# Moving the per-batch sums transpose to the at_ps[0] bank early in each step, with the matching reordering of the sums copy, the DRAM spread and the reloads

A Trainium2 kernel in raw Bass, reviewed for correctness before it was run.

## The reference

~~~python
import numpy as np
import jax
import jax.numpy as jnp
def _softmax(x, axis=-1):
    return jax.nn.softmax(x, axis=axis)
def _gelu(x):
    return jax.nn.gelu(x, approximate=True)
def _silu(x):
    return jax.nn.silu(x)
def _sigmoid(x):
    return jax.nn.sigmoid(x)
def _layernorm(x, axis=-1, eps=1e-05):
    m = jnp.mean(x, axis=axis, keepdims=True)
    v = jnp.var(x, axis=axis, keepdims=True)
    return (x - m) / jnp.sqrt(v + eps)
def _scatter_add(tgt, idx, src, axis=0):
    return tgt.at[idx].add(src)
def _segment_sum(src, seg, n):
    return jax.ops.segment_sum(src, seg, n)
kernel_name = 'mk_adj_preln_d1_adj_r2_6c73da'
def setup_inputs(seed: int=0):
    np.random.seed(seed)
    _w = jnp.asarray
    def _rec_inputs():
        import jax
        import jax.numpy as jnp
        _gk = jax.random.key(seed)
        x = -0.0005207 + 1.001 * jax.random.normal(jax.random.fold_in(_gk, 1), (16, 512, 128), jnp.float32)
        _a = jax.random.bernoulli(jax.random.fold_in(_gk, 2), 0.03125, (16, 512, 512))
        _a = jnp.logical_or(_a, jnp.swapaxes(_a, -1, -2))
        _a = jnp.logical_or(_a, jnp.eye(512, dtype=bool))
        _af = _a.astype(jnp.float32)
        _af = _af * jax.random.uniform(jax.random.fold_in(_gk, 3), (16, 512, 512), jnp.float32, 0.05, 1)
        adj = _af
        return (x, adj)
    x, adj = _rec_inputs()
    def _L0_gnn_setup():
        import jax, jax.numpy as jnp
        import numpy as np
        B, N, F = (8, 512, 128)
        OUT, REL = (128, 16)
        NADJ = 7
        key = jax.random.key(seed)
        k0, k1, k2, k3, k4 = jax.random.split(key, 5)
        features = jax.random.normal(k0, (B, N, F), dtype=jnp.float32)
        A1 = jax.random.uniform(k1, (B, N, N), dtype=jnp.float32)
        A2 = jax.random.uniform(k2, (B, N, N), dtype=jnp.float32)
        W = jax.random.normal(k3, (NADJ, F + REL, OUT), dtype=jnp.float32) * 0.05
        W_edges = jnp.ones((NADJ, REL), dtype=jnp.float32)
        b = jax.random.uniform(k4, (N, OUT), dtype=jnp.float32, minval=-0.05, maxval=0.05)
        return {'features': features, 'A1': A1, 'A2': A2, 'W': W, 'W_edges': W_edges, 'b': b}
    _L0_gnn_all = _L0_gnn_setup()
    _L0_gnn_in = {k: v for k, v in _L0_gnn_all.items() if k in ('W', 'W_edges', 'b')}
    del _L0_gnn_all
    return {'x': x, 'adj': adj, 'L0_gnn_W': _L0_gnn_in['W'], 'L0_gnn_W_edges': _L0_gnn_in['W_edges'], 'L0_gnn_b': _L0_gnn_in['b']}
def reference(x, adj, L0_gnn_W, L0_gnn_W_edges, L0_gnn_b):
    import jax
    import jax.numpy as jnp
    def _L0_gnn_ref(features, A1, A2, W, W_edges, b):
        import jax, jax.numpy as jnp
        import numpy as np
        B, N, F = (8, 512, 128)
        OUT, REL = (128, 16)
        NADJ = 7
        eye = jnp.zeros_like(A1) + jnp.eye(N, dtype=A1.dtype)
        shifted = jnp.roll(eye, 1, axis=0)
        A_fwd = [A1, A2, shifted]
        A_list = A_fwd + [jnp.swapaxes(a, 1, 2) for a in A_fwd]
        A_list.append(eye)
        A = jnp.stack(A_list, axis=0)
        HW = jnp.einsum('bnf,rfo->rbno', features, W[:, :F]) + jnp.einsum('rd,rdo->ro', W_edges, W[:, F:])[:, None, None, :]
        AHW = jnp.einsum('rbnm,rbmo->rbno', A, HW)
        out = jnp.max(AHW, axis=0) + b
        return out
    h = jnp.maximum(_layernorm(x, axis=-1), 0.0)
    x = x + _L0_gnn_ref(h, adj, adj, L0_gnn_W, L0_gnn_W_edges, L0_gnn_b)
    return x
_drawn_inputs = setup_inputs
def setup_inputs(seed=0):
    import zlib
    import numpy as np
    out = dict(_drawn_inputs(seed))
    spreads = {'L0_gnn_W_edges': (1.0, 0.2)}
    factors = {'L0_gnn_b': 8.0}
    for name, (base, spread) in spreads.items():
        noise = np.random.default_rng([zlib.crc32(name.encode()), seed]).standard_normal(out[name].shape)
        drawn = base * np.exp(spread * noise) if base else spread * noise
        out[name] = jnp.asarray(drawn.astype(out[name].dtype))
    for name, factor in factors.items():
        out[name] = (out[name] * factor).astype(out[name].dtype)
    return out
~~~

## The kernel before

This version passed the check below.

Parts that the change does not touch are left out, as marked.

~~~python
from contextlib import ExitStack
import concourse.bass as bass
from concourse import mybir
def gnn_layer(nc, x, adj, W, W_edges, bias, out):
    fp32 = mybir.dt.float32
    fp32r = mybir.dt.float32r
    ALU = mybir.AluOpType
    ACT = mybir.ActivationFunctionType
    B, N, F = x.shape
    R, FE, O = W.shape
    REL = FE - F
    P = 128
    C = N // P
    EPS = 1e-5
    W_DVE = R // 2
    WARM = 8
    FWD, BWD, EYE = (0, 1), (3, 4), (2, 5, 6)
    ORDER = (*EYE, *FWD, *BWD)
    BANK = {EYE[0]: 0, EYE[1]: 1, FWD[0]: 2, FWD[1]: 0, BWD[0]: 2, BWD[1]: 0, EYE[2]: 1}
    SUMS_BANK = 1
    S = 2 * C
    Q = 32
    G = P // Q
    PAIRS = B // 2
    HALF = N // 2
    ctx = ExitStack()
    with ctx:
        def sb(name, shape, dt=fp32):
            return ctx.enter_context(nc.sbuf_tensor(name, shape, dt))
        def bank(name):
            return ctx.enter_context(nc.psum_tensor(name, [P, N], fp32))
        def sem(name):
            return ctx.enter_context(nc.semaphore(name))
        def pair(make, name, *args):
            return [make(f"{name}{q}", *args) for q in range(2)]
        ident = sb("ident", [P, P])
        minus_half, eps, minus_one = (sb(s, [P, C]) for s in ("minus_half", "eps", "minus_one"))
        w_sb = sb("w_sb", [P, R, O])
        w_hi = sb("w_hi", [P, R, O], fp32r)
        w_lo = sb("w_lo", [P, R, O], fp32r)
        we_sb = sb("we_sb", [R * REL, O])
        wedge = sb("wedge", [R * REL, 1])
        own_relation = sb("own_relation", [R * REL, R])
        wedge_cols = sb("wedge_cols", [R * REL, R])
        c_col = sb("c_col", [P, R])
        bias_sb = sb("bias_sb", [P, N])
        warm = sb("warm", [P, N], fp32r)
        a_sb = pair(sb, "a_sb", [P, C, N])
# ... lines 49 to 68 left out
        sums = pair(sb, "sums", [P, 2, C])
        sum_rows = pair(sb, "sum_rows", [S, P])
        sum_all = pair(sb, "sum_all", [P, 2, N])
        fwd_hi = sb("fwd_hi", [P, N], fp32r)
# ... lines 73 to 77 left out
        o_sb = pair(sb, "o_sb", [P, N])
        at_ps = pair(bank, "at_ps")
        turn_ps = bank("turn_ps")
        fwd_ps = bank("fwd_ps")
        bwd_ps = bank("bwd_ps")
        rel_ps = [bank(f"rel_ps{i}") for i in range(3)]
        sums_dram = [nc.dram_tensor(f"sums_dram{q}", [S, P], fp32, kind="Internal").ap() for q in range(2)]
        def is_batch(b, n):
            return isinstance(b, int) and b == n
        def at_from(b, i):
            if i == C - 1 and not is_batch(b, 0):
                return at_last
            return rel_ps[i] if isinstance(b, int) and b == 0 and i < 2 else at_ps[i % 2]
        w_loaded, we_loaded, wedge_loaded, bias_loaded = (
            sem(s) for s in ("w_loaded", "we_loaded", "wedge_loaded", "bias_loaded"))
        a_loaded = [[sem(f"a_loaded{q}_{j}") for j in range(C)] for q in range(2)]
        x_loaded, xp_loaded = pair(sem, "x_loaded"), sem("xp_loaded")
        a_blocks_loaded, first_turned = sem("a_blocks_loaded"), sem("first_turned")
        out_stored = pair(sem, "out_stored")
        sums_stored, sums_spread = pair(sem, "sums_stored"), pair(sem, "sums_spread")
        ident_zeroed, ident_ready, consts_ready = sem("ident_zeroed"), sem("ident_ready"), sem("consts_ready")
        warm_zeroed = sem("warm_zeroed")
# ... lines 100 to 110 left out
        at_hi_ready = [sem(f"at_hi_ready{i}") for i in range(C)]
        at_lo_ready = [sem(f"at_lo_ready{i}") for i in range(C)]
        sums_turned, sum_rows_ready = sem("sums_turned"), sem("sum_rows_ready")
        xb_ready = sem("xb_ready")
        fwd_done, fwd_hi_ready, fwd_lo_ready = sem("fwd_done"), sem("fwd_hi_ready"), sem("fwd_lo_ready")
        bwd_done, bwd_hi_ready, bwd_lo_ready = sem("bwd_done"), sem("bwd_hi_ready"), sem("bwd_lo_ready")
        filled = {r: sem(f"filled{r}") for r in (*FWD, *BWD)}
        rel_done = [sem(f"rel_done{r}") for r in range(R)]
        joined = [sem(f"joined{r}") for r in range(R)]
        best_turned, out_ready = sem("best_turned"), sem("out_ready")
        half_filled, half_done, half_joined, half_stored = (
            sem(s) for s in ("half_filled", "half_done", "half_joined", "half_stored"))
        half_turned, half_out_ready = pair(sem, "half_turned"), pair(sem, "half_out_ready")
        def wait(eng, semaphore, count):
            if not isinstance(count, int) or count > 0:
                eng.wait_ge(semaphore, count)
        def after(k, q):
            return (k, 1) if q == 0 else (k + 1, 0)
        def before(k, q):
            return (k, 0) if q == 1 else (k - 1, 1)
        def rel_bank(b, r):
            return rel_ps[2] if isinstance(b, int) and b == 0 and r == EYE[1] else rel_ps[BANK[r]]
        def later_batches(eng, step):
            step(0, 1, 2)
# ... lines 135 to 150 left out
        def _(sp):
            def load_x(k, q):
                sp.dma_start(x_sb[q][:], x[2 * k + q, :, :].rearrange("(j p) f -> p j f", p=P)).then_inc(x_loaded[q], 16)
            def load_by_blocks(to, nodes, loaded):
                for g in range(G):
                    sp.dma_start(to[g * Q:(g + 1) * Q, :].rearrange("n (c f) -> n c f", f=Q),
                                 by_blocks(nodes)[g]).then_inc(loaded, 16)
            def store_by_blocks(nodes, held, stored):
                for g in range(G):
                    sp.dma_start(by_blocks(nodes)[g],
                                 held[g * Q:(g + 1) * Q, :].rearrange("n (c f) -> n c f", f=Q)).then_inc(stored, 16)
            def load_a(k, q, j):
                sp.dma_start(a_sb[q][:, j, :], adj[2 * k + q, j * P:(j + 1) * P, :]).then_inc(a_loaded[q][j], 16)
            def reload_x(k, q):
                sp.wait_ge(h_ready, 2 * k + q + 1)
                load_x(k + 1, q)
            def load_xp(k, q):
                wait(sp, xb_ready, 2 * k + q)
                load_by_blocks(xp_sb, x[2 * k + q, :, :], xp_loaded)
            def reload_a(k, q):
                b = 2 * k + q
                sp.wait_ge(a_turned[C - 2], b + 1)
                if is_batch(b, 0):
                    sp.wait_ge(first_turned, 1)
                for first in range(0, C, 2):
                    sp.wait_ge(a_lo_ready[first], b + 1)
                    sp.wait_ge(a_lo_ready[first + 1], b + 1)
                    sp.dma_start(a_sb[q][:, first:first + 2, :],
                                 adj[2 * k + 2 + q, first * P:(first + 2) * P, :].rearrange("(j p) m -> p j m", p=P)
                                 ).then_inc(a_loaded[q][first + 1], 16)
            def load_a_blocks(k, q):
                b = 2 * k + q
                wait(sp, a_turned[C - 1], b - 1)
                load_by_blocks(a_blocks, adj[b, :, (C - 1) * P:], a_blocks_loaded)
            def spread_sums(k, q):
                b = 2 * k + q
                sp.wait_ge(sum_rows_ready, b + 1)
                sp.dma_start(sums_dram[q][:, :], sum_rows[q][:]).then_inc(sums_stored[q], 16)
                if is_batch(b, 0):
                    load_by_blocks(bias_sb, bias, bias_loaded)
                sp.wait_ge(sums_stored[q], 16 * (k + 1))
                sp.dma_start(sum_all[q][:].rearrange("p t n -> p (t n)"),
                             sums_dram[q].rearrange("s p -> (s p)").unsqueeze(0).to_broadcast([P, 2 * N])
                             ).then_inc(sums_spread[q], 16)
            def store(k, q):
                sp.wait_ge(out_ready, 2 * k + q + 1)
                store_by_blocks(out[2 * k + q, :, :], o_sb[q], out_stored[q])
            def step(k, q, more, stored=True):
                sums_first = is_batch(2 * k + q, 0) or is_batch(2 * k + q, B - 1)
                if sums_first:
                    spread_sums(k, q)
                if more:
                    reload_x(k, q)
                    reload_a(k, q)
                if stored:
                    store(k - 1, q)
                if not sums_first:
                    spread_sums(k, q)
                load_xp(k, q)
                if more:
                    load_a_blocks(k + 1, q)
            load_x(0, 0)
            for j in range(C):
                load_a(0, 0, j)
            sp.wait_ge(a_loaded[0][0], 16)
            load_x(0, 1)
            sp.dma_start(w_sb[:], W[:, 0:F, :].rearrange("r f o -> f r o")).then_inc(w_loaded, 16)
            for j in range(C):
                load_a(0, 1, j)
            load_a_blocks(0, 1)
            sp.dma_start(we_sb[:], W[:, F:FE, :]).then_inc(we_loaded, 16)
            with nc.allow_non_contiguous_dma(reason="a few hundred bytes, once"):
                sp.dma_start(wedge[:], W_edges.rearrange("r (d one) -> (r d) one", one=1)).then_inc(wedge_loaded, 16)
            step(0, 0, True, stored=False)
            step(0, 1, True, stored=False)
            with sp.Fori(1, PAIRS - 1) as k:
                step(k, 0, True)
                step(k, 1, True)
            step(PAIRS - 1, 0, False)
            step(PAIRS - 1, 1, False)
            store(PAIRS - 1, 0)
            for half in range(2):
                store_half(sp, half, range(0, G // 2))
            sp.wait_ge(out_stored[0], G * 16 * PAIRS)
            sp.wait_ge(out_stored[1], G * 16 * (PAIRS - 1))
            sp.wait_ge(half_stored, 2 * G * 16)
        @block.gpsimd
        def _(pool):
# ... lines 239 to 261 left out
            def add_bias(k, q):
                b = 2 * k + q
                pool.wait_ge(xp_loaded, G * 16 * (b + 1))
                wait(pool, out_ready, b - 1)
                pool.tensor_tensor(xb_sb[q][:], xp_sb[:], bias_sb[:], ALU.add).then_inc(xb_ready, 1)
            def finish(k, q):
                b = 2 * k + q
# ... lines 269 to 272 left out
            def first_step():
# ... lines 274 to 278 left out
                pool.tensor_tensor(w_lo[:, W_DVE:, :], w_sb[:, W_DVE:, :], w_hi[:, W_DVE:, :].bitcast(fp32),
                                   ALU.subtract).then_inc(w_lo_ready, 1)
            def step(k, q, left):
                if is_batch(2 * k + q, 1):
                    split_a(k, q, 0)
                    reciprocal_std(*after(k, q))
                    split_a(k, q, 1)
                    split_a(k, q, 2)
                    split_a(k, q, 3)
                    pool.wait_ge(bias_loaded, G * 16)
                else:
                    if left:
                        reciprocal_std(*after(k, q))
                    split_a(k, q, 2)
                    split_a(k, q, 3)
                    finish(k - 1, q)
                add_bias(*before(k, q))
                if left:
                    ahead = after(k, q)
                    split_h(*ahead)
# ... lines 299 to 320 left out
        def _(act):
            def round_a(k, q, j):
                b = 2 * k + q
                act.wait_ge(a_loaded[q][j if isinstance(k, int) and k == 0 else j // 2 * 2 + 1], 16 * (k + 1))
                wait(act, bwd_done, b - 1)
                wait(act, sums_turned, b - 1)
                act.activation(a_hi[q][:, j, :], a_sb[q][:, j, :], ACT.Copy,
                               accum_out=sums[q][:, 0, j:j + 1]).then_inc(a_hi_ready[j], 1)
            def round_at(k, q, i):
                b = 2 * k + q
                if is_batch(b, 0) and i == C - 1:
                    act.wait_ge(first_turned, 1)
                else:
                    act.wait_ge(a_turned[i], b if i == C - 1 else b + 1)
                wait(act, fwd_done, b - 1)
                wait(act, sums_turned, b - 1)
                act.activation(at_hi[q][:, i, :], at_from(b, i)[:], ACT.Copy,
                               accum_out=sums[q][:, 1, i:i + 1]).then_inc(at_hi_ready[i], 1)
            def normalise(k, q):
                b = 2 * k + q
                act.wait_ge(x_loaded[q], 16 * (k + 1))
                act.wait_ge(shift_ready, b + 1)
                wait(act, h_lo_ready, b - 1)
                wait(act, h_turned, b - 1)
                for j in range(C):
                    last = act.activation(h_sb[q][:, j, :], x_sb[q][:, j, :], ACT.Relu,
                                          bias=shift[q][:, j:j + 1], scale=rstd[q][:, j:j + 1])
                last.then_inc(h_ready, 1)
            def round_ht(k, q):
                b = 2 * k + q
                act.wait_ge(h_turned, b + 1)
                wait(act, rel_done[EYE[-1]], b - 1)
                act.activation(ht_hi[q][:], turn_ps[:], ACT.Copy).then_inc(ht_hi_ready, 1)
            def round_fwd(k, q):
                b = 2 * k + q
                act.wait_ge(fwd_done, b + 1)
                wait(act, rel_done[FWD[-1]], b)
                act.activation(fwd_hi[:], fwd_ps[:], ACT.Copy).then_inc(fwd_hi_ready, 1)
            def round_bwd(k, q):
                b = 2 * k + q
                act.wait_ge(bwd_done, b + 1)
                wait(act, rel_done[BWD[-1]], b)
                act.activation(bwd_hi[:], bwd_ps[:], ACT.Copy).then_inc(bwd_hi_ready, 1)
            def take_sums(k, q, turned_ps=rel_ps[SUMS_BANK]):
                act.wait_ge(sums_turned, 2 * k + q + 1)
                wait(act, sums_stored[q], 16 * k)
                act.activation(sum_rows[q][:], turned_ps[0:S, 0:P], ACT.Copy).then_inc(sum_rows_ready, 1)
            def fill(k, q, r, to, after_it, cols=slice(0, N)):
                act.wait_ge(sums_spread[q], 16 * (k + 1))
                act.activation(to[:, cols], sum_all[q][:, 0 if r in FWD else 1, cols], ACT.Copy,
                               scale=c_col[:, r:r + 1]).then_inc(after_it, 1)
            def join_first(k, q):
                b = 2 * k + q
                r = ORDER[0]
                act.wait_ge(rel_done[r], b + 1)
                wait(act, best_turned, b - 1)
                act.activation(best[q][:], rel_bank(b, r)[:], ACT.Identity,
                               bias=c_col[:, r:r + 1]).then_inc(joined[r], 1)
            def first_step():
                ahead = (0, 1)
                act.wait_ge(w_loaded, 16)
                act.activation(w_hi[:], w_sb[:], ACT.Copy).then_inc(w_hi_ready, 1)
                take_sums(0, 0)
                round_at(*ahead, 0)
                round_at(*ahead, 1)
                normalise(*ahead)
                act.wait_ge(c_ready, 1)
                join_first(0, 0)
                round_fwd(0, 0)
                round_ht(*ahead)
                round_at(*ahead, 2)
                round_at(*ahead, 3)
                round_a(*ahead, 0)
                round_a(*ahead, 1)
            def step(k, q, left):
                b = 2 * k + q
                prev = before(k, q)
                second = is_batch(b, 1)
                if not second:
                    round_at(k, q, 2)
                    round_at(k, q, 3)
                if not left:
                    take_sums(k, q, at_ps[0])
                join_first(k, q)
                if second:
                    act.wait_ge(joined[EYE[1]], b)
                else:
                    act.wait_ge(joined[BWD[0]], b - 1)
                fill(*prev, FWD[0], rel_ps[BANK[FWD[0]]], filled[FWD[0]])
                if second:
                    round_a(k, q, 2)
                act.wait_ge(joined[EYE[0]], b + 1)
                fill(*prev, FWD[1], rel_ps[BANK[FWD[1]]], filled[FWD[1]])
                if second:
                    round_a(k, q, 3)
                    round_bwd(*prev)
                if left:
                    ahead = after(k, q)
                    normalise(*ahead)
                act.wait_ge(joined[FWD[0]], b)
                fill(*prev, BWD[0], rel_ps[BANK[BWD[0]]], filled[BWD[0]])
                if left:
                    round_at(*ahead, 0)
                    take_sums(k, q)
                else:
                    round_fwd(k, q)
                act.wait_ge(joined[FWD[1]], b)
                fill(*prev, BWD[1], rel_ps[BANK[BWD[1]]], filled[BWD[1]])
                if left:
                    round_at(*ahead, 1)
                    round_ht(*ahead)
                    round_fwd(k, q)
                    for j in range(C):
                        round_a(*ahead, j)
                    round_bwd(k, q)
            act.wait_ge(consts_ready, 1)
            act.activation(neg_mean[1][:], minus_one[:], ACT.Copy)
            def normalise_chunk(j):
                act.activation(h_sb[0][:, j, :], x_sb[0][:, j, :], ACT.Relu, bias=shift[0][:, j:j + 1],
                               scale=rstd[0][:, j:j + 1]).then_inc(h_ready if j == C - 1 else h0_ready, 1)
            round_a(0, 0, 0)
            round_a(0, 0, 1)
            act.wait_ge(x_loaded[0], 16)
            act.wait_ge(shift_ready, 1)
            for j in range(C):
                normalise_chunk(j)
            round_a(0, 0, 2)
            round_a(0, 0, 3)
            for i in range(C):
                round_at(0, 0, i)
            round_ht(0, 0)
            first_step()
            later_batches(act, step)
            k, q = PAIRS - 1, 1
            act.wait_ge(joined[BWD[0]], B - 1)
            fill(k, q, FWD[0], rel_ps[BANK[FWD[0]]], filled[FWD[0]])
            act.wait_ge(joined[BWD[1]], B - 1)
            fill(k, q, FWD[1], rel_ps[BANK[FWD[1]]], filled[FWD[1]])
            act.wait_ge(fwd_lo_ready, B)
            fill(k, q, BWD[0], fwd_ps, filled[BWD[0]])
            round_bwd(k, q)
            act.wait_ge(joined[EYE[2]], B)
            fill(k, q, BWD[1], rel_ps[BANK[EYE[2]]], half_filled, slice(0, HALF))
            act.wait_ge(bwd_lo_ready, B)
            fill(k, q, BWD[1], bwd_ps, filled[BWD[1]], slice(HALF, N))
# ... lines 466 to 468 left out
        def _(dve):
# ... lines 470 to 478 left out
            def turn_a_blocks(k, q):
                b = 2 * k + q
                dve.wait_ge(a_blocks_loaded, G * 16 * b)
                if not is_batch(b, 1):
                    dve.wait_ge(at_lo_ready[C - 1], b)
                dve.transpose(at_last[:], a_blocks[:]).then_inc(a_turned[C - 1], 1)
            def round_h(k, q):
# ... lines 486 to 490 left out
            def split_at(k, q, i):
# ... lines 492 to 494 left out
                dve.tensor_tensor(at_lo[q][:, i, :], at_from(b, i)[:], at_hi[q][:, i, :].bitcast(fp32),
                                  ALU.subtract).then_inc(at_lo_ready[i], 1)
            def split_ht(k, q):
                b = 2 * k + q
                dve.wait_ge(ht_hi_ready, b + 1)
                wait(dve, rel_done[EYE[-1]], b - 1)
                dve.tensor_tensor(ht_lo[q][:], turn_ps[:], ht_hi[q][:].bitcast(fp32),
                                  ALU.subtract).then_inc(ht_lo_ready, 1)
# ... lines 503 to 510 left out
            def join(k, q, r, held=None):
                b = 2 * k + q
                held = rel_bank(b, r) if held is None else held
                dve.wait_ge(rel_done[r], b + 1)
                dve.wait_ge(joined[ORDER[ORDER.index(r) - 1]], b + 1)
                if r in EYE:
                    dve.scalar_tensor_tensor(out=best[q][:], in0=held[:], scalar=c_col[:, r:r + 1],
                                             in1=best[q][:], op0=ALU.add, op1=ALU.max).then_inc(joined[r], 1)
                else:
                    dve.tensor_tensor(best[q][:], held[:], best[q][:], ALU.max).then_inc(joined[r], 1)
            def turn_best(k, q):
                b = 2 * k + q
                dve.wait_ge(joined[ORDER[-1]], b + 1)
                wait(dve, out_ready, b - 1)
                dve.transpose(turned[q][:], best[q][:]).then_inc(best_turned, 1)
            def first_step():
# ... lines 527 to 537 left out
                dve.wait_ge(c_multiplied, 1)
                dve.tensor_copy(c_col[:], rel_ps[0][:, 0:R]).then_inc(c_ready, 1)
                round_h(*ahead)
                dve.wait_ge(h_hi_ready, 2)
# ... lines 542 to 545 left out
                split_at(*ahead, 2)
                join(0, 0, EYE[1])
                join(0, 0, EYE[2])
                moments(1, 0)
                dve.wait_ge(bn_done, 3)
                mean_and_variance(0)
                split_at(*ahead, 3)
            def step(k, q, left):
                b = 2 * k + q
                prev = before(k, q)
                if not is_batch(b, 1):
                    split_at(k, q, 2)
                    split_at(k, q, 3)
                split_bwd(*prev)
                join(k, q, EYE[1])
                join(*prev, FWD[0])
                if left:
                    ahead = after(k, q)
                    round_h(*ahead)
                    turn_a_blocks(*ahead)
                join(*prev, FWD[1])
                if left:
                    split_at(*ahead, 0)
                else:
                    split_fwd(k, q)
                if left > 1:
                    moments(k + 1, q)
                join(*prev, BWD[0])
                if left > 1:
                    dve.wait_ge(bn_done, b + 3)
                if left:
                    split_at(*ahead, 1)
                if left > 1:
                    mean_and_variance(q)
                if left:
                    split_fwd(k, q)
                join(*prev, BWD[1])
                if left:
                    split_ht(*ahead)
                else:
                    turn_best(*prev)
                join(k, q, EYE[2])
                if left:
                    turn_best(*prev)
            dve.memset(warm[:].bitcast(fp32), 0.0).then_inc(warm_zeroed, 1)
# ... lines 591 to 603 left out
            def round_h_chunk(j):
                last = j == C - 1
                dve.wait_ge(h_ready if last else h0_ready, 1 if last else j + 1)
                dve.tensor_copy(h_hi[0][:, j, :], h_sb[0][:, j, :]).then_inc(h_hi_ready if last else h0_hi_ready, 1)
            def split_h_chunk(j):
                last = j == C - 1
                dve.wait_ge(h_hi_ready if last else h0_hi_ready, 1 if last else j + 1)
                dve.tensor_tensor(h_lo[0][:, j, :], h_sb[0][:, j, :], h_hi[0][:, j, :].bitcast(fp32),
                                  ALU.subtract).then_inc(h_lo_ready if last else h0_lo_ready, 1)
            split_a(0)
            dve.wait_ge(rstd_ready, 1)
# ... lines 615 to 630 left out
            join(k, q, FWD[0])
            join(k, q, FWD[1])
            join(k, q, BWD[0], fwd_ps)
            dve.wait_ge(joined[BWD[0]], B)
            dve.wait_ge(out_ready, B - 2)
            for half, (held, done, count) in enumerate(((rel_ps[BANK[EYE[2]]], half_done, 1),
                                                        (bwd_ps, rel_done[BWD[1]], B))):
                cols = slice(half * HALF, (half + 1) * HALF)
                dve.wait_ge(done, count)
                dve.tensor_tensor(best[q][:, cols], held[:, cols], best[q][:, cols], ALU.max).then_inc(half_joined, 1)
                dve.wait_ge(half_joined, half + 1)
                dve.transpose(turned[q][:, cols], best[q][:, cols]).then_inc(half_turned[half], 1)
            cols = slice(HALF, N)
            dve.wait_ge(half_turned[1], 1)
            dve.wait_ge(xb_ready, B)
            dve.wait_ge(out_stored[1], G * 16 * (PAIRS - 1))
            dve.tensor_tensor(o_sb[q][:, cols], turned[q][:, cols], xb_sb[q][:, cols], ALU.add).then_inc(half_out_ready[1], 1)
        @block.tensor
        def _(pe):
            def turn_a(k, q, i):
                b = 2 * k + q
                if i == 0:
                    for j in range(C) if isinstance(k, int) and k == 0 else (1, 3):
                        pe.wait_ge(a_loaded[q][j], 16 * (k + 1))
                if i == 2:
                    pe.wait_ge(at_lo_ready[0], b + 1)
                elif i == 0:
                    pe.wait_ge(at_lo_ready[2], b)
                else:
                    pe.wait_ge(at_lo_ready[C - 1 if is_batch(b, 1) else 1], b)
                for j in range(C):
                    last = pe.transpose(at_from(b, i)[:, j * P:(j + 1) * P], a_sb[q][:, j, i * P:(i + 1) * P], ident[:])
                last.then_inc(a_turned[i], 1)
            def turn_h(k, q):
                b = 2 * k + q
                pe.wait_ge(h_ready, b + 1)
                wait(pe, ht_lo_ready, b)
                for j in range(C):
                    last = pe.transpose(turn_ps[:, j * P:(j + 1) * P], h_sb[q][:, j, :], ident[:])
                last.then_inc(h_turned, 1)
            def turn_sums(k, q, to=rel_ps[SUMS_BANK]):
                b = 2 * k + q
                pe.wait_ge(a_hi_ready[C - 1], b + 1)
                pe.wait_ge(at_hi_ready[C - 1], b + 1)
                if is_batch(b, 0):
                    pe.wait_ge(at_lo_ready[1], 1)
                pe.transpose(to[0:S, 0:P], sums[q][:].rearrange("p t c -> p (t c)"), ident[:]).then_inc(sums_turned, 1)
            def passes(out, w_hi_, w_lo_, m_hi, m_lo, start, stop, onto=False):
                pe.matmul(out, w_hi_, m_hi, start=start, stop=False, skip_group_check=onto)
                pe.matmul(out, w_hi_, m_lo, start=False, stop=False, skip_group_check=onto)
                return pe.matmul(out, w_lo_, m_hi, start=False, stop=stop, skip_group_check=onto)
            def bwd(k, q, j):
                b = 2 * k + q
                if isinstance(b, int) and b == 0 and j < C - 1:
                    pe.wait_ge(h0_hi_ready, j + 1)
                    pe.wait_ge(h0_lo_ready, j + 1)
                elif j == 0 or (isinstance(b, int) and b == 0):
                    pe.wait_ge(h_hi_ready, b + 1)
                    pe.wait_ge(h_lo_ready, b + 1)
                if j == 0:
                    wait(pe, bwd_lo_ready, b)
                pe.wait_ge(a_hi_ready[j], b + 1)
                pe.wait_ge(a_lo_ready[j], b + 1)
                last = passes(bwd_ps[:], h_hi[q][:, j, :], h_lo[q][:, j, :], a_hi[q][:, j, :], a_lo[q][:, j, :],
                              j == 0, j == C - 1)
                if j == C - 1:
                    last.then_inc(bwd_done, 1)
            def fwd(k, q, i):
                b = 2 * k + q
                if i == 0:
                    pe.wait_ge(h_hi_ready, b + 1)
                    pe.wait_ge(h_lo_ready, b + 1)
                    wait(pe, fwd_lo_ready, b)
                pe.wait_ge(at_hi_ready[i], b + 1)
                pe.wait_ge(at_lo_ready[i], b + 1)
                last = passes(fwd_ps[:], h_hi[q][:, i, :], h_lo[q][:, i, :], at_hi[q][:, i, :], at_lo[q][:, i, :],
                              i == 0, i == C - 1)
                if i == C - 1:
                    last.then_inc(fwd_done, 1)
            def eye(k, q, r):
                b = 2 * k + q
                if r == EYE[0]:
                    pe.wait_ge(ht_hi_ready, b + 1)
                    pe.wait_ge(ht_lo_ready, b + 1)
                    if is_batch(b, 1):
                        pe.wait_ge(joined[EYE[0]], 1)
                    else:
                        wait(pe, joined[BWD[1]], b - 1)
                elif r == EYE[1]:
                    wait(pe, joined[EYE[2]], b)
                else:
                    pe.wait_ge(sum_rows_ready, b + 1)
                    if not (isinstance(b, int) and b == 0):
                        pe.wait_ge(joined[EYE[1]], b + 1)
                passes(rel_bank(b, r)[:], w_hi[:, r, :], w_lo[:, r, :], ht_hi[q][:], ht_lo[q][:],
                       True, True).then_inc(rel_done[r], 1)
            def along(k, q, r, to=None):
                b = 2 * k + q
                to = rel_ps[BANK[r]] if to is None else to
                pe.wait_ge(filled[r], b + 1)
                if r in FWD:
                    hi, lo = fwd_hi, fwd_lo
                    pe.wait_ge(fwd_hi_ready, b + 1)
                    pe.wait_ge(fwd_lo_ready, b + 1)
                else:
                    hi, lo = bwd_hi, bwd_lo
                    pe.wait_ge(bwd_hi_ready, b + 1)
                    pe.wait_ge(bwd_lo_ready, b + 1)
                passes(to[:], w_hi[:, r, :], w_lo[:, r, :], hi[:], lo[:], False, True, onto=True).then_inc(rel_done[r], 1)
            def first_step():
                ahead = (0, 1)
                bwd(0, 0, 0)
                bwd(0, 0, 1)
                turn_h(0, 0)
                bwd(0, 0, 2)
                fwd(0, 0, 0)
                bwd(0, 0, 3)
                turn_sums(0, 0)
                turn_a(*ahead, 0)
                fwd(0, 0, 1)
                fwd(0, 0, 2)
                turn_a(*ahead, 1)
                fwd(0, 0, 3)
                pe.wait_ge(we_loaded, 16)
                pe.wait_ge(wedge_cols_ready, 1)
                pe.matmul(rel_ps[0][:, 0:R], we_sb[:], wedge_cols[:], start=True, stop=True).then_inc(c_multiplied, 1)
                pe.wait_ge(w_hi_ready, 1)
                pe.wait_ge(w_lo_ready, 2)
                pe.wait_ge(c_ready, 1)
                eye(0, 0, EYE[0])
                eye(0, 0, EYE[1])
                turn_h(*ahead)
                eye(0, 0, EYE[2])
                turn_a(*ahead, 2)
            def step(k, q, left):
                b = 2 * k + q
                ahead, prev = after(k, q), before(k, q)
                fwd(k, q, 0)
                eye(k, q, EYE[0])
                fwd(k, q, 1)
                if not left:
                    pe.wait_ge(at_lo_ready[2], B)
                    turn_sums(k, q, at_ps[0])
                eye(k, q, EYE[1])
                fwd(k, q, 2)
                along(*prev, FWD[0])
                fwd(k, q, 3)
                along(*prev, FWD[1])
                if left:
                    turn_a(*ahead, 0)
                    turn_a(*ahead, 1)
                    turn_h(*ahead)
                    pe.wait_ge(joined[EYE[1]], b + 1)
                    turn_sums(k, q)
                bwd(k, q, 0)
                along(*prev, BWD[0])
                bwd(k, q, 1)
                along(*prev, BWD[1])
                bwd(k, q, 2)
                eye(k, q, EYE[2])
                bwd(k, q, 3)
                if left:
                    turn_a(*ahead, 2)
            pe.wait_ge(warm_zeroed, 1)
            for _ in range(WARM):
                pe.matmul(rel_ps[2][:], warm[:, 0:P], warm[:], start=True, stop=True)
            pe.wait_ge(ident_ready, 1)
            for j in range(C):
                pe.wait_ge(a_loaded[0][j], 16)
                for i in range(C):
                    last = pe.transpose(at_from(0, i)[:, j * P:(j + 1) * P], a_sb[0][:, j, i * P:(i + 1) * P], ident[:])
                    if j == C - 1:
                        last.then_inc(first_turned if i == C - 1 else a_turned[i], 1)
            first_step()
            later_batches(pe, step)
            k, q = PAIRS - 1, 1
            along(k, q, FWD[0])
            along(k, q, FWD[1])
            along(k, q, BWD[0], fwd_ps)
            r = BWD[1]
            for half, (to, ready, count, done) in enumerate(((rel_ps[BANK[EYE[2]]], half_filled, 1, half_done),
                                                             (bwd_ps, filled[r], B, rel_done[r]))):
                cols = slice(half * HALF, (half + 1) * HALF)
                pe.wait_ge(ready, count)
                passes(to[:, cols], w_hi[:, r, :], w_lo[:, r, :], bwd_hi[:, cols], bwd_lo[:, cols],
                       False, True, onto=True).then_inc(done, 1)
_INS = ["x", "adj", "L0_gnn_W", "L0_gnn_W_edges", "L0_gnn_b"]
def kernel(**inputs):
# ... lines 819 to 824 left out
    for name in _INS:
        a = np.ascontiguousarray(inputs[name])
        arrays[f"in_{name}"] = a
        args.append(nc.dram_tensor(f"in_{name}", a.shape, mybir.dt.from_np(a.dtype), kind="ExternalInput").ap())
    out = nc.dram_tensor("out", inputs["x"].shape, mybir.dt.float32, kind="ExternalOutput").ap()
# ... lines 830 to 833 left out
~~~

## The change

The row and column sums of each batch are to be turned as early as possible in the batch's own step, so that their round trip through DRAM is over well before the next step's fills need them. From batch 1 on the turn goes into `at_ps[0]`, which is idle once part 2 of the transposed adjacency has been split, and this frees the relation bank that it shared before. ScalarE copies the sums right after `join_first`. The sync queue stores them first, issues the adjacency reload while the store is in flight, and then spreads them.

~~~diff
--- before.py
+++ after.py
@@ -16,9 +16,8 @@
     WARM = 8
     FWD, BWD, EYE = (0, 1), (3, 4), (2, 5, 6)
     ORDER = (*EYE, *FWD, *BWD)
     BANK = {EYE[0]: 0, EYE[1]: 1, FWD[0]: 2, FWD[1]: 0, BWD[0]: 2, BWD[1]: 0, EYE[2]: 1}
-    SUMS_BANK = 1
     S = 2 * C
     Q = 32
     G = P // Q
     PAIRS = B // 2
@@ -181,32 +180,33 @@
             def load_a_blocks(k, q):
                 b = 2 * k + q
                 wait(sp, a_turned[C - 1], b - 1)
                 load_by_blocks(a_blocks, adj[b, :, (C - 1) * P:], a_blocks_loaded)
+            def store_sums(k, q):
+                sp.wait_ge(sum_rows_ready, 2 * k + q + 1)
+                sp.dma_start(sums_dram[q][:, :], sum_rows[q][:]).then_inc(sums_stored[q], 16)
             def spread_sums(k, q):
-                b = 2 * k + q
-                sp.wait_ge(sum_rows_ready, b + 1)
-                sp.dma_start(sums_dram[q][:, :], sum_rows[q][:]).then_inc(sums_stored[q], 16)
-                if is_batch(b, 0):
-                    load_by_blocks(bias_sb, bias, bias_loaded)
                 sp.wait_ge(sums_stored[q], 16 * (k + 1))
                 sp.dma_start(sum_all[q][:].rearrange("p t n -> p (t n)"),
                              sums_dram[q].rearrange("s p -> (s p)").unsqueeze(0).to_broadcast([P, 2 * N])
                              ).then_inc(sums_spread[q], 16)
             def store(k, q):
                 sp.wait_ge(out_ready, 2 * k + q + 1)
                 store_by_blocks(out[2 * k + q, :, :], o_sb[q], out_stored[q])
             def step(k, q, more, stored=True):
-                sums_first = is_batch(2 * k + q, 0) or is_batch(2 * k + q, B - 1)
-                if sums_first:
-                    spread_sums(k, q)
-                if more:
+                store_sums(k, q)
+                if is_batch(2 * k + q, 0):
+                    load_by_blocks(bias_sb, bias, bias_loaded)
+                elif more:
+                    reload_a(k, q)
+                spread_sums(k, q)
+                if is_batch(2 * k + q, 0):
                     reload_x(k, q)
                     reload_a(k, q)
                 if stored:
                     store(k - 1, q)
-                if not sums_first:
-                    spread_sums(k, q)
+                if more and not is_batch(2 * k + q, 0):
+                    reload_x(k, q)
                 load_xp(k, q)
                 if more:
                     load_a_blocks(k + 1, q)
             load_x(0, 0)
@@ -360,9 +360,9 @@
                 b = 2 * k + q
                 act.wait_ge(bwd_done, b + 1)
                 wait(act, rel_done[BWD[-1]], b)
                 act.activation(bwd_hi[:], bwd_ps[:], ACT.Copy).then_inc(bwd_hi_ready, 1)
-            def take_sums(k, q, turned_ps=rel_ps[SUMS_BANK]):
+            def take_sums(k, q, turned_ps=at_ps[0]):
                 act.wait_ge(sums_turned, 2 * k + q + 1)
                 wait(act, sums_stored[q], 16 * k)
                 act.activation(sum_rows[q][:], turned_ps[0:S, 0:P], ACT.Copy).then_inc(sum_rows_ready, 1)
             def fill(k, q, r, to, after_it, cols=slice(0, N)):
@@ -379,9 +379,9 @@
             def first_step():
                 ahead = (0, 1)
                 act.wait_ge(w_loaded, 16)
                 act.activation(w_hi[:], w_sb[:], ACT.Copy).then_inc(w_hi_ready, 1)
-                take_sums(0, 0)
+                take_sums(0, 0, rel_ps[1])
                 round_at(*ahead, 0)
                 round_at(*ahead, 1)
                 normalise(*ahead)
                 act.wait_ge(c_ready, 1)
@@ -398,11 +398,10 @@
                 second = is_batch(b, 1)
                 if not second:
                     round_at(k, q, 2)
                     round_at(k, q, 3)
-                if not left:
-                    take_sums(k, q, at_ps[0])
                 join_first(k, q)
+                take_sums(k, q)
                 if second:
                     act.wait_ge(joined[EYE[1]], b)
                 else:
                     act.wait_ge(joined[BWD[0]], b - 1)
@@ -420,9 +419,8 @@
                 act.wait_ge(joined[FWD[0]], b)
                 fill(*prev, BWD[0], rel_ps[BANK[BWD[0]]], filled[BWD[0]])
                 if left:
                     round_at(*ahead, 0)
-                    take_sums(k, q)
                 else:
                     round_fwd(k, q)
                 act.wait_ge(joined[FWD[1]], b)
                 fill(*prev, BWD[1], rel_ps[BANK[BWD[1]]], filled[BWD[1]])
@@ -655,8 +653,9 @@
                 if i == 2:
                     pe.wait_ge(at_lo_ready[0], b + 1)
                 elif i == 0:
                     pe.wait_ge(at_lo_ready[2], b)
+                    pe.wait_ge(sum_rows_ready, b)
                 else:
                     pe.wait_ge(at_lo_ready[C - 1 if is_batch(b, 1) else 1], b)
                 for j in range(C):
                     last = pe.transpose(at_from(b, i)[:, j * P:(j + 1) * P], a_sb[q][:, j, i * P:(i + 1) * P], ident[:])
@@ -667,14 +666,13 @@
                 wait(pe, ht_lo_ready, b)
                 for j in range(C):
                     last = pe.transpose(turn_ps[:, j * P:(j + 1) * P], h_sb[q][:, j, :], ident[:])
                 last.then_inc(h_turned, 1)
-            def turn_sums(k, q, to=rel_ps[SUMS_BANK]):
+            def turn_sums(k, q, to=at_ps[0]):
                 b = 2 * k + q
                 pe.wait_ge(a_hi_ready[C - 1], b + 1)
                 pe.wait_ge(at_hi_ready[C - 1], b + 1)
-                if is_batch(b, 0):
-                    pe.wait_ge(at_lo_ready[1], 1)
+                pe.wait_ge(at_lo_ready[1 if is_batch(b, 0) else 2], b + 1)
                 pe.transpose(to[0:S, 0:P], sums[q][:].rearrange("p t c -> p (t c)"), ident[:]).then_inc(sums_turned, 1)
             def passes(out, w_hi_, w_lo_, m_hi, m_lo, start, stop, onto=False):
                 pe.matmul(out, w_hi_, m_hi, start=start, stop=False, skip_group_check=onto)
                 pe.matmul(out, w_hi_, m_lo, start=False, stop=False, skip_group_check=onto)
@@ -717,12 +715,12 @@
                     else:
                         wait(pe, joined[BWD[1]], b - 1)
                 elif r == EYE[1]:
                     wait(pe, joined[EYE[2]], b)
-                else:
-                    pe.wait_ge(sum_rows_ready, b + 1)
-                    if not (isinstance(b, int) and b == 0):
-                        pe.wait_ge(joined[EYE[1]], b + 1)
+                elif is_batch(b, 0):
+                    pe.wait_ge(sum_rows_ready, 1)
+                else:
+                    pe.wait_ge(joined[EYE[1]], b + 1)
                 passes(rel_bank(b, r)[:], w_hi[:, r, :], w_lo[:, r, :], ht_hi[q][:], ht_lo[q][:],
                        True, True).then_inc(rel_done[r], 1)
             def along(k, q, r, to=None):
                 b = 2 * k + q
@@ -744,9 +742,9 @@
                 turn_h(0, 0)
                 bwd(0, 0, 2)
                 fwd(0, 0, 0)
                 bwd(0, 0, 3)
-                turn_sums(0, 0)
+                turn_sums(0, 0, rel_ps[1])
                 turn_a(*ahead, 0)
                 fwd(0, 0, 1)
                 fwd(0, 0, 2)
                 turn_a(*ahead, 1)
@@ -767,11 +765,9 @@
                 ahead, prev = after(k, q), before(k, q)
                 fwd(k, q, 0)
                 eye(k, q, EYE[0])
                 fwd(k, q, 1)
-                if not left:
-                    pe.wait_ge(at_lo_ready[2], B)
-                    turn_sums(k, q, at_ps[0])
+                turn_sums(k, q)
                 eye(k, q, EYE[1])
                 fwd(k, q, 2)
                 along(*prev, FWD[0])
                 fwd(k, q, 3)
@@ -779,10 +775,8 @@
                 if left:
                     turn_a(*ahead, 0)
                     turn_a(*ahead, 1)
                     turn_h(*ahead)
-                    pe.wait_ge(joined[EYE[1]], b + 1)
-                    turn_sums(k, q)
                 bwd(k, q, 0)
                 along(*prev, BWD[0])
                 bwd(k, q, 1)
                 along(*prev, BWD[1])
~~~

## The check

The check is the build for the chip, then a run in the instruction-level simulator with its race detector on. The run must end, and the outputs must be finite and agree with the reference within bounds. The ways it can end:

A. it passes
B. a data race: two accesses to the same memory (SBUF, PSUM or DRAM) that nothing orders, a PSUM bank conflict among them
C. a semaphore race: a wait that different increments can meet, or an increment or clear that is not ordered with a wait and can change what the wait sees
D. deadlock or hang: instructions wait on each other for ever, whether the build finds the cycle, the simulator stops, or the run times out
E. NaN or inf turns up in an output or on the way
F. wrong values: finite, but they differ from the reference by more than the check allows
G. a read of memory that was never written or still holds another tile's data, or an access out of bounds
H. the build refuses the kernel: no space, an operand or instruction that the hardware rules do not allow, or a check of the builder such as low-precision accumulation
I. the chip stops the program with an error

## The review, before the run

**Bank `at_ps[0]`.** Its users in turn for batch b are `turn_a(b,0)`, `turn_a(b,2)`, `turn_sums(b)` and `turn_a(b+1,0)`.
- `turn_sums` waits `at_lo_ready[1 if is_batch(b, 0) else 2] >= b+1`. `split_at(b,2)` comes after `round_at(b,2)`, so both readers of part 2 are done.
- The next `turn_a(...,0)` has the new wait `pe.wait_ge(sum_rows_ready, b)`, so `take_sums` has read the bank. This is safe.

**Bank `rel_ps[1]`.** Batch 0 keeps its sums there. `eye(0,0,EYE[2])` still waits `sum_rows_ready >= 1`. Later batches use the bank for EYE[1] and EYE[2], ordered by `joined[EYE[1]]` and `joined[EYE[2]]`, and the last batch also for the first half of BWD[1], filled after `joined[EYE[2]]`. This is safe.

**`sums[q]`.** `round_a` and `round_at` wait `sums_turned >= b-1`, so batch b-2 has been turned before its buffer is written again. This is safe.

**`sum_rows[q]`, `sums_dram[q]`, `sum_all[q]`.**
- `take_sums` waits `sums_stored[q] >= 16*k`.
- `spread_sums(b)` now precedes `store(k-1,q)`, so it no longer gets its order from `out_ready`. It runs after `sum_rows_ready >= b+1`. ScalarE raises that count in step b, after the fills of batch b-2 in step b-1, so the overwrite of `sum_all[q]` is ordered by ScalarE's queue.
- The last batch already relied on the same order in the old version.

**Sync queue.** `reload_a` before the spread needs `a_turned[2]` and the `a_lo_ready` counts of batch b. In steady state none of these needs the spread of batch b. Batch 0 keeps its old order.

**Steady state, b >= 2.** PE reaches `turn_sums(b)` after `fwd(k,q,1)`.
- `a_hi_ready[3] >= b+1` comes from the `round_a(*ahead, j)` loop at the end of ScalarE's step b-1.
- `at_hi_ready[3]` comes from the first lines of ScalarE's step b.
- `at_lo_ready[2]` comes from the first lines of VectorE's step b.
- All of these precede `take_sums` in their queues, so there is no cycle.

**Batch 1.** This is the place that deserves the least trust, because its roundings are scheduled differently.
- `first_step` on ScalarE ends with `round_a(*ahead, 0)` and `round_a(*ahead, 1)` only. Parts 2 and 3 of batch 1 are rounded inside step (0,1), under `if second:`. `round_a(k, q, 2)` follows the FWD[0] fill and `round_a(k, q, 3)` follows the FWD[1] fill.
- When that step begins, `a_hi_ready[3]` is 1, from `round_a(0, 0, 3)`.
- ScalarE's new order in the step is `join_first(0,1)`, then `take_sums(0,1)`. The latter stops at `act.wait_ge(sums_turned, 2 * k + q + 1)`, which is 2.
- The second increment of `sums_turned` is PE's `turn_sums(0,1)`. Its first wait is `pe.wait_ge(a_hi_ready[C - 1], b + 1)`, that is `a_hi_ready[3] >= 2`.
- That count can come only from `round_a(0,1,3)`, which stands behind the blocked `take_sums` in ScalarE's in-order queue. No other visible code increments `a_hi_ready[3]`, and the `accum_out` sums are a ScalarE product.

PE therefore waits for ScalarE and ScalarE for PE. GpSimd then stalls in `split_a` of parts 2 and 3, and sync stalls in `store_sums(0,1)` at `sum_rows_ready >= 2`.

The old order avoided this. `take_sums` came after `round_at(*ahead, 0)`, behind both late `round_a` calls, and PE turned the sums after `turn_h(*ahead)`.

**What runs before that point.** Batch 0 keeps its bank and its order. The extra wait in `turn_a(0,1,0)`, `sum_rows_ready >= 1`, is met by `take_sums(0, 0, rel_ps[1])`, which depends on nothing later. No race or wrong read appears earlier, and no operand shape or dtype changes.

Chances: A 2%, B 2%, C 1%, D 93%, E 0%, F 1%, G 0%, H 1%, I 0%.

Forecast: D.

## The result

The version deadlocked.

~~~text
DeadlockException: Deadlock detected!
simulate(): machine quiescent with 9 timeline(s) still parked — deadlock:
  core 0 I-1091: parked on SemWait { wait: SyncWait { sync_type: semaphore, id: 174, ant_name: Some("bwd_hi_ready"), wait_mode: sem_ge_imm, wait_value: Some(1), wait_reg: None }, receive_overhead_ns: 7 }
  core 0 I-1093: parked on DeviceAcquire { device: Engine { engine: DVE, component: WAIT_STAGE }, role: OTHER, parts: DeviceParts { mask: 65535, mode: 0 } }
  core 0 I-1554: parked on SemWait { wait: SyncWait { sync_type: semaphore, id: 150, ant_name: Some("a_hi_ready3"), wait_mode: sem_ge_imm, wait_value: Some(2), wait_reg: None }, receive_overhead_ns: 12 }
  core 0 I-414: parked on SemWait { wait: SyncWait { sync_type: semaphore, id: 149, ant_name: Some("a_hi_ready2"), wait_mode: sem_ge_imm, wait_value: Some(2), wait_reg: None }, receive_overhead_ns: 35 }
  core 0 I-416: parked on DeviceAcquire { device: Engine { engine: Pool, component: WAIT_STAGE }, role: OTHER, parts: DeviceParts { mask: 65535, mode: 0 } }
  core 0 I-418: parked on DeviceAcquire { device: Engine { engine: Pool, component: WAIT_STAGE }, role: OTHER, parts: DeviceParts { mask: 65535, mode: 0 } }
  core 0 I-644: parked on SemWait { wait: SyncWait { sync_type: semaphore, id: 167, ant_name: Some("sums_turned"), wait_mode: sem_ge_imm, wait_value: Some(2), wait_reg: None }, receive_overhead_ns: 8 }
  core 0 I-646: parked on DeviceAcquire { device: Engine { engine: Activation, component: WAIT_STAGE }, role: OTHER, parts: DeviceParts { mask: 65535, mode: 0 } }
  core 0 I-98: parked on SemWait { wait: SyncWait { sync_type: semaphore, id: 168, ant_name: Some("sum_rows_ready"), wait_mode: sem_ge_imm, wait_value: Some(2), wait_reg: None }, receive_overhead_ns: 0 }
  Core 0: ACT waits for PE, PE waits for ACT.
  The program has branches, so an instruction said to be still to come may never run.
  Core 0: ACT is stuck at I-644 (Activation, kernel.py:367): sums_turned (Sem167) is 1 and must be >= 2. PE I-1555 (Matmult, kernel.py:675) would add 1, but comes 1 instruction after I-1554, where PE is stuck; 4 more instructions would add to it.
  Core 0: PE is stuck at I-1554 (EventSemaphore, just before kernel.py:675): a_hi_ready3 (Sem150) is 1 and must be >= 2. ACT I-654 (Activation, kernel.py:327) would add 1, but comes 6 instructions after I-644, where ACT is stuck; 4 more instructions would add to it.
[cut]
~~~

## The repair

A later version passed the same check. Against the failing version:

~~~diff
--- before.py
+++ after.py
@@ -187,30 +187,33 @@
             def spread_sums(k, q):
                 sp.wait_ge(sums_stored[q], 16 * (k + 1))
                 sp.dma_start(sum_all[q][:].rearrange("p t n -> p (t n)"),
                              sums_dram[q].rearrange("s p -> (s p)").unsqueeze(0).to_broadcast([P, 2 * N])
                              ).then_inc(sums_spread[q], 16)
             def store(k, q):
                 sp.wait_ge(out_ready, 2 * k + q + 1)
                 store_by_blocks(out[2 * k + q, :, :], o_sb[q], out_stored[q])
             def step(k, q, more, stored=True):
+                if is_batch(2 * k + q, 1):
+                    reload_x(k, q)
+                    reload_a(k, q)
                 store_sums(k, q)
                 if is_batch(2 * k + q, 0):
                     load_by_blocks(bias_sb, bias, bias_loaded)
-                elif more:
+                elif more and not is_batch(2 * k + q, 1):
                     reload_a(k, q)
                 spread_sums(k, q)
                 if is_batch(2 * k + q, 0):
                     reload_x(k, q)
                     reload_a(k, q)
                 if stored:
                     store(k - 1, q)
-                if more and not is_batch(2 * k + q, 0):
+                if more and not is_batch(2 * k + q, 0) and not is_batch(2 * k + q, 1):
                     reload_x(k, q)
                 load_xp(k, q)
                 if more:
                     load_a_blocks(k + 1, q)
             load_x(0, 0)
             for j in range(C):
                 load_a(0, 0, j)
             sp.wait_ge(a_loaded[0][0], 16)
             load_x(0, 1)
@@ -394,19 +397,20 @@
                 round_a(*ahead, 1)
             def step(k, q, left):
                 b = 2 * k + q
                 prev = before(k, q)
                 second = is_batch(b, 1)
                 if not second:
                     round_at(k, q, 2)
                     round_at(k, q, 3)
                 join_first(k, q)
-                take_sums(k, q)
+                if not second:
+                    take_sums(k, q)
                 if second:
                     act.wait_ge(joined[EYE[1]], b)
                 else:
                     act.wait_ge(joined[BWD[0]], b - 1)
                 fill(*prev, FWD[0], rel_ps[BANK[FWD[0]]], filled[FWD[0]])
                 if second:
                     round_a(k, q, 2)
                 act.wait_ge(joined[EYE[0]], b + 1)
                 fill(*prev, FWD[1], rel_ps[BANK[FWD[1]]], filled[FWD[1]])
@@ -414,18 +418,20 @@
                     round_a(k, q, 3)
                     round_bwd(*prev)
                 if left:
                     ahead = after(k, q)
                     normalise(*ahead)
                 act.wait_ge(joined[FWD[0]], b)
                 fill(*prev, BWD[0], rel_ps[BANK[BWD[0]]], filled[BWD[0]])
                 if left:
                     round_at(*ahead, 0)
+                    if second:
+                        take_sums(k, q, rel_ps[1])
                 else:
                     round_fwd(k, q)
                 act.wait_ge(joined[FWD[1]], b)
                 fill(*prev, BWD[1], rel_ps[BANK[BWD[1]]], filled[BWD[1]])
                 if left:
                     round_at(*ahead, 1)
                     round_ht(*ahead)
                     round_fwd(k, q)
                     for j in range(C):
@@ -648,36 +654,38 @@
             def turn_a(k, q, i):
                 b = 2 * k + q
                 if i == 0:
                     for j in range(C) if isinstance(k, int) and k == 0 else (1, 3):
                         pe.wait_ge(a_loaded[q][j], 16 * (k + 1))
                 if i == 2:
                     pe.wait_ge(at_lo_ready[0], b + 1)
                 elif i == 0:
                     pe.wait_ge(at_lo_ready[2], b)
-                    pe.wait_ge(sum_rows_ready, b)
+                    if not is_batch(b, 2):
+                        pe.wait_ge(sum_rows_ready, b)
                 else:
                     pe.wait_ge(at_lo_ready[C - 1 if is_batch(b, 1) else 1], b)
                 for j in range(C):
                     last = pe.transpose(at_from(b, i)[:, j * P:(j + 1) * P], a_sb[q][:, j, i * P:(i + 1) * P], ident[:])
                 last.then_inc(a_turned[i], 1)
             def turn_h(k, q):
                 b = 2 * k + q
                 pe.wait_ge(h_ready, b + 1)
                 wait(pe, ht_lo_ready, b)
                 for j in range(C):
                     last = pe.transpose(turn_ps[:, j * P:(j + 1) * P], h_sb[q][:, j, :], ident[:])
                 last.then_inc(h_turned, 1)
             def turn_sums(k, q, to=at_ps[0]):
                 b = 2 * k + q
                 pe.wait_ge(a_hi_ready[C - 1], b + 1)
                 pe.wait_ge(at_hi_ready[C - 1], b + 1)
-                pe.wait_ge(at_lo_ready[1 if is_batch(b, 0) else 2], b + 1)
+                if not is_batch(b, 1):
+                    pe.wait_ge(at_lo_ready[1 if is_batch(b, 0) else 2], b + 1)
                 pe.transpose(to[0:S, 0:P], sums[q][:].rearrange("p t c -> p (t c)"), ident[:]).then_inc(sums_turned, 1)
             def passes(out, w_hi_, w_lo_, m_hi, m_lo, start, stop, onto=False):
                 pe.matmul(out, w_hi_, m_hi, start=start, stop=False, skip_group_check=onto)
                 pe.matmul(out, w_hi_, m_lo, start=False, stop=False, skip_group_check=onto)
                 return pe.matmul(out, w_lo_, m_hi, start=False, stop=stop, skip_group_check=onto)
             def bwd(k, q, j):
                 b = 2 * k + q
                 if isinstance(b, int) and b == 0 and j < C - 1:
                     pe.wait_ge(h0_hi_ready, j + 1)
@@ -710,22 +718,23 @@
                 if r == EYE[0]:
                     pe.wait_ge(ht_hi_ready, b + 1)
                     pe.wait_ge(ht_lo_ready, b + 1)
                     if is_batch(b, 1):
                         pe.wait_ge(joined[EYE[0]], 1)
                     else:
                         wait(pe, joined[BWD[1]], b - 1)
                 elif r == EYE[1]:
                     wait(pe, joined[EYE[2]], b)
-                elif is_batch(b, 0):
-                    pe.wait_ge(sum_rows_ready, 1)
-                else:
-                    pe.wait_ge(joined[EYE[1]], b + 1)
+                else:
+                    if is_batch(b, 0) or is_batch(b, 1):
+                        pe.wait_ge(sum_rows_ready, b + 1)
+                    if not is_batch(b, 0):
+                        pe.wait_ge(joined[EYE[1]], b + 1)
                 passes(rel_bank(b, r)[:], w_hi[:, r, :], w_lo[:, r, :], ht_hi[q][:], ht_lo[q][:],
                        True, True).then_inc(rel_done[r], 1)
             def along(k, q, r, to=None):
                 b = 2 * k + q
                 to = rel_ps[BANK[r]] if to is None else to
                 pe.wait_ge(filled[r], b + 1)
                 if r in FWD:
                     hi, lo = fwd_hi, fwd_lo
                     pe.wait_ge(fwd_hi_ready, b + 1)
@@ -760,28 +769,32 @@
                 turn_h(*ahead)
                 eye(0, 0, EYE[2])
                 turn_a(*ahead, 2)
             def step(k, q, left):
                 b = 2 * k + q
                 ahead, prev = after(k, q), before(k, q)
                 fwd(k, q, 0)
                 eye(k, q, EYE[0])
                 fwd(k, q, 1)
-                turn_sums(k, q)
+                if not is_batch(b, 1):
+                    turn_sums(k, q)
                 eye(k, q, EYE[1])
                 fwd(k, q, 2)
                 along(*prev, FWD[0])
                 fwd(k, q, 3)
                 along(*prev, FWD[1])
                 if left:
                     turn_a(*ahead, 0)
                     turn_a(*ahead, 1)
                     turn_h(*ahead)
+                if is_batch(b, 1):
+                    pe.wait_ge(joined[EYE[1]], b + 1)
+                    turn_sums(k, q, rel_ps[1])
                 bwd(k, q, 0)
                 along(*prev, BWD[0])
                 bwd(k, q, 1)
                 along(*prev, BWD[1])
                 bwd(k, q, 2)
                 eye(k, q, EYE[2])
                 bwd(k, q, 3)
                 if left:
                     turn_a(*ahead, 2)
~~~

## Which parts matter

Each of these was run through the same check:

- the repair without its part at lines 674 to 722 (from `pe.wait_ge(at_lo_ready[1 if is_batch(b, 0) else 2], b + 1)`) of the failing version: passed the check
- the repair without its part at lines 199 to 207 (from `elif more:`) of the failing version: failed with a data race ("RaceCondition: Single-core race (core 0) / WRITE(a_sb1) without proper synchronization with prior op WRITE(a_sb1) that updates a_loaded1_1 to 32, but this WRITE only waited on a_loaded1_1 >= 16. Both are SDMA packets (numbered per (queue, engine) ring, over the whole run, in the order their producers registered them): prior is packets on HWDGE queue of SP (qSPDynamicHW) engines 0,1,2,3,4,5,6,7,8,9,10,11,12,13,14,15 (#35 on engine 0); current is packets on HWDGE queue of SP (qSPDynamicHW) engines 0,1,2,3,4,5,6,7,8,9,10,11,12,13,14,15 (#38 on engine 0): sa")
- the repair without its part at lines 769 to 779 (from `turn_sums(k, q)`) of the failing version: gave wrong values ("output 0 (16, 512, 128): relative error 1.147e-01 (under 2e-2 is asked for); farthest at (1, 104, 123): 1.4399313926696777 for 16.44001007080078")
- only the part of the repair at lines 196 to 196 (from `store_sums(k, q)`) of the failing version: deadlocked, as before
- only the part of the repair at lines 199 to 207 (from `elif more:`) of the failing version: deadlocked, as before
- only the part of the repair at lines 403 to 423 (from `take_sums(k, q)`) of the failing version: deadlocked, as before

## Why

The fault is the place of two calls in the step of batch 1, whose roundings are scheduled differently from every other batch.

**ScalarE, in code order.** `first_step` calls `round_a` for blocks 0 and 1 of batch 1 only. In step (0,1) come `join_first`, then `take_sums(k, q)`, and only later, under `if second:`, `round_a(k, q, 2)` and `round_a(k, q, 3)`. The waiter, `take_sums`, stands before the holder, `round_a(0,1,3)`.

**PE, in code order.** `turn_sums(k, q)` follows `fwd(k,q,1)`. Its wait `pe.wait_ge(a_hi_ready[C - 1], b + 1)` stands before the transpose that increments `sums_turned`.

With b = 1, `take_sums` needs `sums_turned` at 2, and it is 1 from batch 0. PE needs `a_hi_ready[3]` at 2, and it is 1 from `round_a(0,0,3)`. ScalarE waits for PE's transpose and PE waits for ScalarE's rounding, and each missing increment is behind the wait in its own queue. The tool reports these values: I-644 on `sums_turned`, I-1554 on `a_hi_ready3`, with the increment 1 instruction and 6 instructions further on.

The other waits follow. Sync lacks `sum_rows_ready` 2. GpSimd lacks `a_hi_ready2` 2. VectorE lacks `bwd_hi_ready` 1, since `round_bwd(*prev)` is also behind `take_sums`.

**What removes it.**
- The ScalarE part (lines 403 to 423) moves batch 1's `take_sums` behind both late `round_a` calls, as in the old kernel. This breaks the reported cycle. Alone it still deadlocked. By the code a second cycle then arises: `turn_a(1,0,0)` waits `sum_rows_ready >= 2`, while `take_sums(0,1)` now follows `round_at(1,0,0)`, which needs that turn's `a_turned[0]`. That run's text is not printed, so this reading is from the code.
- `if not is_batch(b, 2):` in `turn_a` drops that wait. No run isolates this line. It is harmless because batch 1's sums no longer lie in `at_ps[0]`.
- The PE part (lines 769 to 779) turns batch 1's sums later, into `rel_ps[1]`. Without it the repair finished with wrong values, so the cycle is broken without it. It puts the sums in the bank that `take_sums(k, q, rel_ps[1])` reads; otherwise they go to `at_ps[0]`. The worst error being in batch 1 fits.

By the code these together cure the fault rather than hide it, though no run applies these three alone: both engines again have a feasible order.

**What is not needed.** The repair passed without lines 674 to 722. The `at_lo_ready` wait that they skip is already met, because VectorE's `first_step` calls `split_at(*ahead, 2)`. The `sum_rows_ready` wait that they add to EYE[2] is covered by code: `along(*prev, BWD[1])` waits for a fill that follows `take_sums` on ScalarE.

**The sync lines.** Lines 196 and 199 to 207 each deadlocked when applied alone. The race without 199 to 207 is that variant's own: `reload_a(0,1)` is then issued twice, and the second write to `a_sb1` is not ordered after the first. It does not show that the reloads had to move. In the code shown, nothing before batch 1's `take_sums` needs them, but dropping both sync parts together is not run.

## On a chip

The fault would also hang a chip, because neither in-order engine can reach the increment that the other waits for. The code shows the cycle, and the Trainium skill, "Debugging Trainium Hangs", names an unsatisfiable set of semaphore waits as a usual cause of a kernel hang. No run on a chip is shown.

## The review in hindsight

The review forecast D and named the cause. The deciding step was to leave the steady state, which it found free of cycles, and to trace batch 1 with real counts: `a_hi_ready[3]` is 1, PE asks for 2, and the only source "stands behind the blocked `take_sums` in ScalarE's in-order queue". The tool's two stuck instructions and their values are exactly these.

Its predicted stalls on GpSimd and sync also appear in the message. It did not list VectorE, which parks on `bwd_hi_ready` because `round_bwd(*prev)` is behind `take_sums` too. That is an omission in the consequences, not in the cause.

It rightly read the old order as the reason why the earlier kernel ran, and the repair restores that order for batch 1. Its clearance of the `sum_all` overwrite is consistent with the repaired version, which keeps `spread_sums` ahead of `store` and passes. It does not mention the second cycle through `turn_a`, which by the code arises only once `take_sums` is moved back, so the forecast did not need it.

## What to carry to other kernels

When a wait is moved earlier in an in-order queue, list every increment that it depends on, directly or through another engine, and check that none stands behind it in the same queue. Do this separately for each specially scheduled trip: here the steady state was free of this cycle and only batch 1 had it. When a consumer is moved back, check again the waits added for the new order and the bank at both ends, since moving ScalarE alone still deadlocked and leaving PE's turn in place gave wrong values.
